# A change to a kernel

A Trainium2 kernel in raw Bass. Each change is traced through the code before it is run; then its result is given, and at the end why.

## The inputs

From the reference program:

~~~python
kernel_name = 'mk_lm_tower_d1_tok_ids256_r4_776507'
~~~

The reference program's inputs, by name, type and shape:

~~~text
x: int32 [8, 2048]
L0_tok_ple_table: float32 [32000, 512]
L0_attn_Wq_comp: float32 [64, 64]
L0_attn_Wkv_comp: float32 [64, 64]
L0_attn_Wqc: float32 [64, 48]
L0_attn_Wqr: float32 [64, 16]
L0_attn_Wkc: float32 [64, 48]
L0_attn_Wkr: float32 [64, 16]
L0_attn_Wv: float32 [64, 64]
L0_ffn_route_id: int32 [64]
L0_ffn_Wi: float32 [128, 64]
L0_ffn_bi: float32 [128]
L0_ffn_Wr: float32 [2, 16, 128, 128]
L0_ffn_br: float32 [2, 16, 128]
L0_ffn_Ws: float32 [2, 1, 128, 128]
L0_ffn_bs: float32 [2, 1, 128]
L0_ffn_Wo: float32 [64, 128]
L0_ffn_bo: float32 [64]
~~~

## The kernel

This version passes the check below. Parts that the changes do not touch are left out, as marked.

~~~python
from contextlib import ExitStack
import concourse.bass as bass
import numpy as np
from concourse import mybir
from concourse.alu_op_type import AluOpType as ALU
ACT = mybir.ActivationFunctionType
AX = mybir.AxisListType
F32 = mybir.dt.float32
F32R = mybir.dt.float32r
BF16 = mybir.dt.bfloat16
I32 = mybir.dt.int32
P = 128
D = 64
BATCH, SEQ = 8, 2048
VOCAB, HIDDEN = 32000, 512
SLICE = 3
ROPE = 16
HID, N_LAYERS, N_EXPERTS = 128, 2, 16
ROUTED = BATCH * SEQ // 64
EPS = 1e-5
TILES = SEQ // P
QB = 512
BLOCKS = SEQ // QB
TPB = QB // P
EW = N_LAYERS * HID + N_LAYERS
WOW = 96
NEG = -1e30
def attention_chunks():
    chunks = []
    for i in range(BLOCKS):
        for kt in range(0, TPB * i, 2):
            chunks.append((i, [(kt, 0, QB, 0, ""), (kt + 1, 0, QB, QB, "")]))
        k = TPB * i
        chunks.append((i, [(k, 0, 512, 0, "edge"), (k + 1, 128, 384, 512, "edge")]))
        chunks.append((i, [(k + 2, 256, 256, 0, "edge"), (k + 3, 256, 256, 256, "full+edge")]))
    return chunks
CHUNKS = attention_chunks()
NS = len(CHUNKS)
LAST = [max(n for n, ch in enumerate(CHUNKS) if ch[0] == i) for i in range(BLOCKS)]
PBUF = 3
DVE_ALONE = (5, 6)
LAG = 2
def max_pieces():
    return [(t, g) for t in range(TILES) for g in range(t // TPB + 1)]
PIECES = max_pieces()
NM = len(PIECES)
T_EVENTS = sorted(
# ... lines 48 to 51 left out
    + [(s, 1, "mT", c) for c, s in enumerate((12, 16, NS + 2, NS + 10))]
)
NT = len(T_EVENTS)
T_ORDER = [(k, c) for _, _, _, k, c in sorted((s % NS, pt, s >= NS, k, c) for s, pt, k, c in T_EVENTS)]
T_TAIL = [(k, c) for s, _, k, c in T_EVENTS if s >= NS]
MAX_AT = {10: 2, 11: 2, 13: 2, 14: 3, 15: 3}
MAX_AT.update({s: 2 for s in range(16, NS + 10)})
F_EVENTS = sorted(
    [(h // 2, h % 2, "attn", i) for i, h in enumerate((8, 16, 2, 4))]
    + [(min(h + 2 * j, 2 * NS - 1) // 2, min(h + 2 * j, 2 * NS - 1) % 2, k, c) for c, h in enumerate((19, 22, 29, 32))
       for j, k in enumerate(("x2T", "in", "mlp0", "mlp1", "out"))])
NF = len(F_EVENTS)
NF0 = 2
F_ORD = {(k, c): n for n, (_, _, k, c) in enumerate(F_EVENTS)}
F_ORD0 = {("attn", i): i for i in range(NF0)}
def tower_kernel(nc, ids, table, consts, rope, small, wi, wo, wr, ws, brt, bst, bi, bo, route, out):
    table_rows = table.rearrange("v (s d) -> (v s) d", d=D)
    out_v = out.rearrange("b (t p) d -> b p t d", p=P)
    with ExitStack() as ctx:
        def sb(name, shape, dt=F32):
            return ctx.enter_context(nc.sbuf_tensor(name, shape, dt))
        def bank(name, n=1):
            return ctx.enter_context(nc.psum_tensor(name, [P, 512 * n], F32))
        def sem(name):
            return ctx.enter_context(nc.semaphore(name))
        ident = sb("ident", [P, P])[:, :]
        conb = sb("conb", [P, 4 * P], BF16)
        identb, full_edge, edge, edge_q = conb[:, 0:P], conb[:, P:3 * P], conb[:, 2 * P:3 * P], conb[:, 3 * P:4 * P]
# ... lines 80 to 83 left out
        wi_h = sb("wi_h", [P, HID], F32R)
        wi_l = sb("wi_l", [P, HID], F32R)
        wo_sb = sb("wo_sb", [P, WOW])
        experts = sb("experts", [P, N_EXPERTS + 1, EW])
        bi_sb = sb("bi_sb", [P, 1])
# ... lines 89 to 96 left out
        G = [sb(f"G{n}", [P, TILES, D]) for n in range(2)]
# ... lines 98 to 100 left out
        XT = sb("XT", [P, QB])
        QK = sb("QK", [P, TPB, P])
        rt = sb("rt", [P, 2, TPB, 2, ROPE])
        QKs = sb("QKs", [P, TPB, 4 * D], F32R)
        QT = sb("QT", [P, QB], F32R)
        K1 = [sb(f"K1{n}", [P, SEQ], F32R) for n in range(2)]
        K2 = [sb(f"K2{n}", [P, SEQ], F32R) for n in range(2)]
        Q1 = [sb(f"Q1{n}", [P, SEQ], F32R) for n in range(2)]
        Q2 = [sb(f"Q2{n}", [P, SEQ], F32R) for n in range(2)]
        pm = [sb(f"pm{n}", [P, TPB, BLOCKS]) for n in range(2)]
        nm = [sb(f"nm{n}", [P, TPB]) for n in range(2)]
        mrow = sb("mrow", [TPB, P], F32R)
        prob_h = [sb(f"prob_h{n}", [P, 1024], F32R) for n in range(PBUF)]
        prob_l = [sb(f"prob_l{n}", [P, 1024], F32R) for n in range(PBUF)]
        prob = [sb(f"prob{n}", [P, 1024]) for n in range(2)]
# ... lines 116 to 120 left out
        YS = sb("YS", [P, QB])
# ... lines 122 to 124 left out
        H1b = sb("H1b", [P, TILES, D])
        X2s = sb("X2s", [P, TILES, P], F32R)
        X2T = sb("X2T", [P, QB], F32R)
        hid = [sb(f"hid{n}", [P, QB]) for n in range(3)]
        wexp = [sb(f"wexp{n}", [P, 2, EW]) for n in range(2)]
        O = [sb(f"O{n}", [P, TPB, D]) for n in range(2)]
        S = [bank(f"S{n}", 2) for n in range(2)]
        Y = bank("Y")
        M = bank("M")
        T = bank("T")
        F = bank("F")
# ... lines 136 to 142 left out
        hres_in = sem("hres_in")
# ... lines 144 to 155 left out
        mrow_in = sem("mrow_in")
# ... lines 157 to 162 left out
        m_full, m_free = sem("m_full"), sem("m_free")
        t_full, t_free = sem("t_full"), sem("t_free")
        f_full, f_free = sem("f_full"), sem("f_free")
        h1_done = sem("h1_done")
        h1b_ready = sem("h1b_ready")
        w_in = [sem(f"w_in{n}") for n in range(2)]
        out_dma = [sem(f"out_dma{n}") for n in range(2)]
        def due(n):
            return not isinstance(n, int) or n > 0
        def t_at(k, c, b):
            tail = (k, c) in T_TAIL
            if isinstance(b, int) and b == 0 and not tail:
                return [o for o in T_ORDER if o not in T_TAIL].index((k, c))
            n = T_ORDER.index((k, c))
            if isinstance(b, int) and b == BATCH - 1 and tail:
                n = T_TAIL.index((k, c))
            return NT * (b + tail) - len(T_TAIL) + n
        def f_at(k, c, it):
            if isinstance(it, int) and it == 0:
                return F_ORD0[k, c]
            n = F_ORD[k, c]
            if isinstance(it, int) and it == BATCH and k != "attn":
                n -= sum(1 for i in range(NF0) if F_ORD["attn", i] < n)
            return NF * it + (NF0 - NF) + n
        def piece_at(step, tail):
            s = step + NS * tail
            if s not in MAX_AT:
                return []
            first = sum(n for x, n in MAX_AT.items() if x < s)
            return list(range(first, first + MAX_AT[s]))
        def lagging(b, par, s, lag):
            return (b, par, s - lag) if s >= lag else (b - 1, 1 - par, s - lag + NS)
        def exists(b):
            return not isinstance(b, int) or 0 <= b < BATCH
        def cut(s):
            _, parts = CHUNKS[s]
            width = parts[-1][3] + parts[-1][2]
            return width, width if s in DVE_ALONE else width * 5 // 8
        def by_pool(b, s):
            return (NS - len(DVE_ALONE)) * b + sum(1 for m in range(s + 1) if m not in DVE_ALONE)
        def iteration(step_of, b, par):
            for s in range(NS):
                step_of(b, par, s)
        def run(eng, prologue, step_of):
            prologue()
            for b in (-2, -1, 0):
                iteration(step_of, b, b % 2)
            with eng.Fori(0, 3) as j:
                iteration(step_of, j * 2 + 1, 1)
                iteration(step_of, j * 2 + 2, 0)
            for b in (7, 8):
                iteration(step_of, b, b % 2)
        def on(b):
            if not isinstance(b, int):
                return True, True, True, True
            return 0 <= b < BATCH, 0 < b <= BATCH, -1 <= b < BATCH - 1, b < BATCH - 2
        block = ctx.enter_context(nc.Block())
        @block.sync
        def _(sp):
# ... lines 222 to 237 left out
            def step(b, par, s):
                attends, before, prepares, _ = on(b)
                if s == 0 and isinstance(b, int) and b == 0:
                    sp.wait_ge(ready, 4)
                if s == 13 and prepares:
                    if isinstance(b, int):
                        sp.wait_ge(gathered, 256 * (b + 2))
                    if due(b):
                        sp.wait_ge(h1b_ready, b)
                    sp.dma_start(H1[1 - par][:, :, :], G[1 - par][:, :, :]).then_inc(hres_in, 16)
                for (ev, _, k, c) in T_EVENTS:
                    if ev == s and prepares:
                        nb = b + 1
                        cols = slice(QB * c, QB * c + QB)
                        if k == "kT":
                            sp.wait_ge(t_free, t_at("kT", c, nb) + 1)
                            sp.dma_start(K2[1 - par][0:D, cols].bitcast(F32),
                                         K1[1 - par][0:D, cols].bitcast(F32)).then_inc(dup[c % 2], 16)
                        if k == "qT":
                            sp.wait_ge(t_free, t_at("qT", c, nb) + 1)
                            for dst, src in ((Q1[1 - par][0:D, cols], QT[D:P, :]), (Q1[1 - par][D:P, cols], QT[D:P, :]),
                                             (Q2[1 - par][0:D, cols], QT[0:D, :])):
                                sp.dma_start(dst.bitcast(F32), src.bitcast(F32)).then_inc(dup[c % 2], 16)
                    tail = ev - NS == s and attends
                    if (ev == s and prepares or tail) and k == "mT":
                        nb, q = (b, par) if tail else (b + 1, 1 - par)
                        sp.wait_ge(t_free, t_at("mT", c, nb) + 1)
                        sp.dma_start(Q2[q][D:D + 1, QB * c:QB * c + QB].bitcast(F32),
                                     mrow[:, :].bitcast(F32)).then_inc(mrow_in, 16)
                for (ev, _, k, c) in F_EVENTS:
                    if k == "x2T" and s == ev - 2 and before:
                        if c >= 2:
                            sp.wait_ge(f_free, f_at("mlp1", c - 2, b) + 1)
                        for r in range(2):
                            e = sp.value_load(route_e[0:1, bass.ds(8 * (b - 1) + 2 * c + r, 1)],
                                              min_val=0, max_val=N_EXPERTS)
                            sp.dma_start(wexp[c % 2][:, r, :], experts[:, bass.ds(e, 1), :].rearrange(
                                "p a n -> p (a n)")).then_inc(w_in[c % 2], 16)
                    if k == "out" and s == ev and before:
                        sp.wait_ge(f_free, f_at("out", c, b) + 1)
                        sp.dma_start(out_v[bass.ds(b - 1, 1), :, TPB * c:TPB * c + TPB, :].rearrange(
                            "a p t d -> (a p) t d"), O[c % 2][:, :, :]).then_inc(out_dma[c % 2], 16)
            run(sp, prologue, step)
            for n in range(2):
                sp.wait_ge(out_dma[n], 16 * (2 * BATCH + 1))
        @block.gpsimd
        def _(pool):
            def prologue():
                nc.gpsimd.memset(gate[:, :], 0.0)
                for n, x in enumerate((1.0 / D, EPS, -0.5)):
                    nc.gpsimd.memset(lnc[:, n:n + 1], x)
                nc.gpsimd.drain()
            def centre(n, src):
                p, st = nc.gpsimd, stat[n]
                p.tensor_tensor(st[:, 1, :], st[:, 0, :], lnc[:, 0:1].broadcast_to([P, TILES]), ALU.mult)
                p.drain()
                p.tensor_tensor(xn[n][:, :, :], src, st[:, 1, :].unsqueeze(2).broadcast_to([P, TILES, D]),
                                ALU.subtract).then_inc(ln_xc[n], 1)
            def normalise(n):
                p, st = nc.gpsimd, stat[n]
                for row, op in ((2, ALU.mult), (3, ALU.add), (4, ALU.pow)):
                    p.tensor_tensor(st[:, row + 1, :], st[:, row, :],
                                    lnc[:, row - 2:row - 1].broadcast_to([P, TILES]), op)
                    p.drain()
                p.tensor_tensor(xn[n][:, :, :], xn[n][:, :, :],
                                st[:, 5, :].unsqueeze(2).broadcast_to([P, TILES, D]), ALU.mult).then_inc(ln_x[n], 1)
            def step(b, par, s):
                attends, before, prepares, looks = on(b)
                lb, _, ls = lagging(b, par, s, 1)
                if exists(lb) and ls not in DVE_ALONE:
                    width, w = cut(ls)
                    pool.wait_ge(p_ready, NS * lb + ls + 1)
                    nc.gpsimd.tensor_tensor(prob_l[ls % PBUF][:, w:width], prob[ls % 2][:, w:width],
                                            prob_h[ls % PBUF][:, w:width].bitcast(F32),
                                            ALU.subtract).then_inc(pl_pool, 1)
                if s == 17 and looks:
                    pool.wait_ge(ln_sum[0], b + 3)
                    centre(0, G[par][:, :, :])
                if s == 19 and looks:
                    pool.wait_ge(ln_var[0], b + 3)
                    normalise(0)
                for (ev, _, k, c) in T_EVENTS:
                    if k == "proj" and ev == s and prepares:
                        nb = b + 1
                        pool.wait_ge(t_free, t_at("proj", c, nb) + 1)
                        r = QK[:, :, :].rearrange("p t (a d) -> p t a d", a=2)[:, :, :, D - ROPE:D]
                        cos, sin = (rope_sb[:, n, TPB * c:TPB * c + TPB] for n in range(2))
                        for half in range(2):
                            nc.gpsimd.tensor_tensor(rt[:, 1, :, :, half::2], r[:, :, :, 1 - half::2],
                                                    sin[:, :, :, half::2], ALU.mult)
                        nc.gpsimd.tensor_tensor(rt[:, 0], r, cos, ALU.mult).then_inc(turned, 1)
                        pool.wait_ge(turned, 4 * nb + c + 1)
                        nc.gpsimd.tensor_tensor(r, rt[:, 0], rt[:, 1], ALU.add).then_inc(roped, 1)
                if s == 2 and before:
                    pool.wait_ge(ln_sum[1], b)
                    centre(1, H1[1 - par][:, :, :])
                if s == 5 and before:
                    pool.wait_ge(ln_var[1], b)
                    normalise(1)
                if s == 1 and looks:
                    pool.wait_ge(rows_ready, b + 3)
                    if due(16 * (b + 1)):
                        pool.wait_ge(hres_in, 16 * (b + 1))
                    nc.gpsimd.tensor_tensor(gate[:, :], gate[:, :], gate[:, :], ALU.mult)
                if 1 <= s <= TILES and looks:
                    nc.gpsimd.indirect_dma_start(
                        out=G[par][:, s - 1, :], out_offset=None, in_=table_rows,
                        in_offset=bass.IndirectOffsetOnAxis(ap=rows_now[:, s - 1:s], axis=0),
                    ).then_inc(gathered, 16)
                if s == 12 and before:
                    pool.wait_ge(h1_done, 4 * b)
                    if not isinstance(b, int) or b > 1:
                        pool.wait_ge(f_free, f_at("out", 3, b - 1) + 1)
                    nc.gpsimd.tensor_tensor(H1b[:, :, :], H1[1 - par][:, :, :],
                                            bo_sb[:, :].unsqueeze(1).broadcast_to([P, TILES, D]),
                                            ALU.add).then_inc(h1b_ready, 1)
            run(pool, prologue, step)
        @block.scalar
        def _(act):
            def prologue():
                pass
            def relu(dst, src, bias):
                return nc.scalar.activation(dst, src, ACT.Relu, bias=bias)
            def step(b, par, s):
# ... lines 362 to 373 left out
                for point in range(2):
                    if point == 1 and attends:
                        if due(n - 1):
                            act.wait_ge(pl_dve, n - 1)
                            act.wait_ge(pl_pool, by_pool(b, s - 2) if s >= 2 else by_pool(b - 1, s - 2 + NS))
                        nc.scalar.activation(prob[s % 2][:, 0:width], S[s % 2][:, 0:width],
                                             ACT.Exp).then_inc(p_ready, 1)
                    lb, _, ls = lagging(b, par, s, LAG)
                    if point == 1 and exists(lb) and ls in LAST:
                        act.wait_ge(p_used, NS * lb + ls + 1)
                        nc.scalar.activation(YS[:, :], Y[:, :], ACT.Copy).then_inc(y_free, 1)
                    for (ev, pt, k, c) in T_EVENTS:
                        tail = ev - NS == s and attends
                        if pt != point or not (ev == s and prepares or tail):
                            continue
                        nb, q = (b, par) if tail else (b + 1, 1 - par)
                        act.wait_ge(t_full, t_at(k, c, nb) + 1)
                        cols = slice(QB * c, QB * c + QB)
                        if k == "xT":
# ... lines 393 to 397 left out
                        if k == "qT":
                            if due(64 * (2 * nb + (c + 1) // 2)):
                                act.wait_ge(dup[(c + 1) % 2], 64 * (2 * nb + (c + 1) // 2))
                            ins = nc.scalar.activation(QT[:, :], T[:, :], ACT.Copy)
                        if k == "mT":
                            if due(16 * (4 * nb + c)):
                                act.wait_ge(mrow_in, 16 * (4 * nb + c))
                            ins = nc.scalar.activation(mrow[:, :], T[0:TPB, 0:P], ACT.Copy, scale=-1.0)
                        ins.then_inc(t_free, 1)
                    for (ev, pt, k, c) in F_EVENTS:
                        if pt != point or ev != s or not before or k in ("attn", "out"):
                            continue
                        act.wait_ge(f_full, f_at(k, c, b) + 1)
                        if k == "x2T":
                            ins = nc.scalar.activation(X2T[:, :], F[:, :], ACT.Copy)
                        if k == "in":
                            ins = relu(hid[0][:, :], F[:, :], bi_sb[:, 0:1])
                        if k in ("mlp0", "mlp1"):
                            layer = int(k[3])
                            for r in range(2):
                                ins = relu(hid[layer + 1][:, ROUTED * r:ROUTED * r + ROUTED],
                                           F[:, ROUTED * r:ROUTED * r + ROUTED],
                                           wexp[c % 2][:, r, 2 * HID + layer:2 * HID + layer + 1])
                        ins.then_inc(f_free, 1)
                if s == 2 and prepares:
                    act.wait_ge(ln_x[0], b + 2)
                    if due(NS * b):
                        act.wait_ge(p_used, NS * b)
                    nc.scalar.activation(Xs[1 - par][:, :, 0:D], xn[0][:, :, :], ACT.Copy).then_inc(ln_h[0], 1)
                if s == 3 and before:
                    act.wait_ge(ln_xc[1], b)
# ... lines 429 to 440 left out
        def _(pe):
            def prologue():
                pe.wait_ge(load, 16 * 5)
                pe.wait_ge(ready, 2)
                nc.tensor.matmul(T[:, P:P + D], sm[:, 0:P], sm[:, 256:320], start=True, stop=True)
                nc.tensor.matmul(T[:, P + D:2 * P], sm[:, P:2 * P], sm[:, 320:384], start=True, stop=True)
                nc.tensor.matmul(T[:, 2 * P:2 * P + D], smc[:, :], sm[:, 384:448], start=True,
                                 stop=True).then_inc(folded, 1)
                pe.wait_ge(ready, 3)
            def scores(b, par, s):
                n = NS * b + s
                i, parts = CHUNKS[s]
                if due(n - 1):
                    pe.wait_ge(p_ready, n - 1)
                if s == 0:
                    for d in dup:
                        pe.wait_ge(d, 128 * (b + 1))
                    pe.wait_ge(mrow_in, 16 * (4 * b + 2))
                if s == LAST[1] + 1:
                    pe.wait_ge(mrow_in, 16 * (4 * b + 3))
                if s == LAST[2] + 1:
                    pe.wait_ge(mrow_in, 16 * (4 * b + 4))
                for kt, q0, w, col, mask in parts:
                    dst = S[s % 2][:, col:col + w]
                    qs = slice(QB * i + q0, QB * i + q0 + w)
                    ks = slice(P * kt, P * kt + P)
                    nc.tensor.matmul(dst, K1[par][:, ks], Q1[par][:, qs], start=True, stop=False)
                    ins = nc.tensor.matmul(dst, K2[par][:, ks], Q2[par][:, qs], start=False, stop=not mask)
                    if mask == "edge":
                        ins = nc.tensor.matmul(dst[:, 0:P], identb, edge, start=False, stop=True)
                    if mask == "full+edge":
                        ins = nc.tensor.matmul(dst, identb, full_edge, start=False, stop=True)
                ins.then_inc(s_full, 1)
            def values(b, par, s):
                i, parts = CHUNKS[s]
                first = s == 0 or CHUNKS[s - 1][0] != i
                pe.wait_ge(ph_ready, NS * b + s + 1)
                if s == 0:
                    pe.wait_ge(ones_in, b + 1)
                if first:
                    if due(4 * b + i):
                        pe.wait_ge(y_free, 4 * b + i)
                for low in range(2):
                    if low:
                        pe.wait_ge(pl_dve, NS * b + s + 1)
                        pe.wait_ge(pl_pool, by_pool(b, s))
                    for n, (kt, q0, w, col, _) in enumerate(parts):
                        last = s in LAST and n == len(parts) - 1 and low == 1
                        ins = nc.tensor.matmul(Y[:, q0:q0 + w], Xs[par][:, kt, :],
                                               (prob_l if low else prob_h)[s % PBUF][:, col:col + w],
                                               start=first and n == 0 and low == 0, stop=last)
                ins.then_inc(p_used, 1)
            def turn(k, c, nb, q):
                at = t_at(k, c, nb)
                if due(at):
                    pe.wait_ge(t_free, at)
                for j in range(TPB):
                    t = TPB * c + j
                    dst = T[:, P * j:P * j + P]
                    if k == "xT":
                        if j == 0 and c == 0:
                            pe.wait_ge(ln_l[0], nb + 1)
                        ins = nc.tensor.transpose(dst, Xs[q][:, t, :].bitcast(F32), ident)
                    if k == "proj":
                        if j == 0:
                            pe.wait_ge(t_free, t_at("xT", c, nb) + 1)
                        ins = nc.tensor.matmul(dst, XT[:, P * j:P * j + P], wqk[:, :], start=True, stop=True)
                    if k == "kT":
                        if j == 0:
                            pe.wait_ge(split, 4 * nb + c + 1)
                        ins = nc.tensor.transpose(dst, QKs[:, j, 2 * D:4 * D].bitcast(F32), ident)
                    if k == "qT":
                        ins = nc.tensor.transpose(dst, QKs[:, j, 0:2 * D].bitcast(F32), ident)
                if k == "mT":
                    pe.wait_ge(nm_ready, 4 * nb + c + 1)
                    ins = nc.tensor.transpose(T[0:TPB, 0:P], nm[c % 2][:, :], ident)
                ins.then_inc(t_full, 1)
            def piece(n, nb, q):
                t, g = PIECES[n]
                c = t // TPB
                if t % TPB == 0 and g == 0:
                    pe.wait_ge(dup[c % 2], 64 * (2 * nb + c // 2 + 1))
                if due(NM * nb + n):
                    pe.wait_ge(m_free, NM * nb + n)
                w = min(QB, P * (t + 1) - QB * g)
                last = g == c
                nc_w = max(w, 2 * P)
                ins = nc.tensor.matmul(M[:, 0:nc_w], Q1[q][:, P * t:P * t + P],
                                       K1[q][:, QB * g:QB * g + nc_w], start=True, stop=not last)
                if last:
                    ins = nc.tensor.matmul(M[:, w - P:w], identb, edge_q, start=False, stop=True)
                ins.then_inc(m_full, 1)
            def mlp(k, c, b):
                if due(f_at(k, c, b)):
                    pe.wait_ge(f_free, f_at(k, c, b))
                if k == "attn":
                    pe.wait_ge(y_free, 4 * b + c + 1 if c < NF0 else 4 * b + c - 3)
                    for j in range(TPB):
                        ins = nc.tensor.matmul(F[:, P * j:P * j + P], YS[:, P * j:P * j + P], wv[:, :],
                                               start=True, stop=True)
                if k == "x2T":
                    if c == 0:
                        pe.wait_ge(ln_l[1], b)
                    for j in range(TPB):
                        ins = nc.tensor.transpose(F[:, P * j:P * j + P], X2s[:, TPB * c + j, :].bitcast(F32), ident)
                if k == "in":
                    pe.wait_ge(f_free, f_at("x2T", c, b) + 1)
                    nc.tensor.matmul(F[:, :], wi_h[:, :], X2T[:, :], start=True, stop=False)
                    ins = nc.tensor.matmul(F[:, :], wi_l[:, :], X2T[:, :], start=False, stop=True)
                if k in ("mlp0", "mlp1"):
                    layer = int(k[3])
                    pe.wait_ge(f_free, f_at("in" if layer == 0 else "mlp0", c, b) + 1)
                    if layer == 0:
                        pe.wait_ge(w_in[c % 2], 32 * (2 * (b - 1) + c // 2 + 1))
                    for r in range(2):
                        cols = slice(ROUTED * r, ROUTED * r + ROUTED)
                        ins = nc.tensor.matmul(F[:, cols], wexp[c % 2][:, r, HID * layer:HID * layer + HID],
                                               hid[layer][:, cols], start=True, stop=True)
                if k == "out":
                    pe.wait_ge(f_free, f_at("mlp1", c, b) + 1)
                    for j in range(TPB):
                        ins = nc.tensor.matmul(F[:, P * j:P * j + WOW], hid[2][:, P * j:P * j + P],
                                               wo_sb[:, :], start=True, stop=True)
                ins.then_inc(f_full, 1)
            def step(b, par, s):
                attends, before, prepares, _ = on(b)
                if s == 0 and isinstance(b, int) and b == 0:
                    pe.wait_ge(ready, 4)
                if attends:
                    scores(b, par, s)
                todo = [(n, b + 1, 1 - par) for n in piece_at(s, 0)] if prepares else []
                todo += [(n, b, par) for n in piece_at(s, 1)] if attends else []
                half = (len(todo) + 1) // 2
                for point in range(2):
                    if point == 1:
                        lb, lpar, ls = lagging(b, par, s, LAG)
                        if exists(lb):
                            values(lb, lpar, ls)
                    now = todo[half:] if point else todo[:half]
                    if now:
                        piece(*now.pop(0))
                    for (ev, pt, k, c) in T_EVENTS:
                        if pt == point and ev == s and prepares:
                            turn(k, c, b + 1, 1 - par)
                        if pt == point and ev - NS == s and attends:
                            turn(k, c, b, par)
                    if now:
                        piece(*now.pop(0))
                    for (ev, pt, k, c) in F_EVENTS:
                        if pt == point and ev == s and (attends if k == "attn" and c < NF0 else before):
                            mlp(k, c, b)
            run(pe, prologue, step)
        @block.vector
        def _(dve):
# ... lines 595 to 654 left out
            def sums(n, which, src):
                nc.vector.tensor_reduce(stat[n][:, 2 * which, :], src, AX.X, ALU.add).then_inc(
                    (ln_sum if which == 0 else ln_var)[n], 1)
            def low_part(n, xs):
                nc.vector.tensor_tensor(xs[:, :, D:P], xn[n][:, :, :], xs[:, :, 0:D].bitcast(F32),
                                        ALU.subtract).then_inc(ln_l[n], 1)
            def reduce_piece(n, nb):
                t, g = PIECES[n]
                c = t // TPB
                w = min(QB, P * (t + 1) - QB * g)
                dve.wait_ge(m_full, NM * nb + n + 1)
                nc.vector.tensor_reduce(pm[c % 2][:, t % TPB, g:g + 1], M[:, 0:w], AX.X, ALU.max).then_inc(m_free, 1)
                if t % TPB == TPB - 1 and g == c:
                    nc.vector.drain()
                    nc.vector.tensor_reduce(nm[c % 2][:, :], pm[c % 2][:, :, 0:c + 1], AX.X, ALU.max).then_inc(nm_ready, 1)
                    nc.vector.drain()
            def step(b, par, s):
# ... lines 672 to 675 left out
                if s == 0 and looks and not (isinstance(b, int) and b == -2):
                    if due(256 * (b + 2)):
                        dve.wait_ge(gathered, 256 * (b + 2))
                    v.tensor_copy(rows_now[:, :], rows_all[:, bass.ds(TILES * (b + 2), TILES)]).then_inc(rows_ready, 1)
                if s == 17 and looks:
                    dve.wait_ge(gathered, 256 * (b + 3))
                    sums(0, 0, G[par][:, :, :])
                if s == 19 and looks:
                    dve.wait_ge(ln_sq[0], b + 3)
                    sums(0, 1, xn[1][:, :, :])
                todo = [(n, b + 1) for n in piece_at(s, 0)] if prepares else []
                todo += [(n, b) for n in piece_at(s, 1)] if attends else []
                half = (len(todo) + 1) // 2
                for point in range(2):
                    for one in (todo[half:] if point else todo[:half]):
                        reduce_piece(*one)
                    lb, _, ls = lagging(b, par, s, 1)
                    if point == 0 and s == 3 and prepares:
                        dve.wait_ge(ln_h[0], b + 2)
                        low_part(0, Xs[1 - par])
                    if point == 0 and exists(lb):
                        _, w = cut(ls)
                        dve.wait_ge(p_ready, NS * lb + ls + 1)
                        v.tensor_tensor(prob_l[ls % PBUF][:, 0:w], prob[ls % 2][:, 0:w],
                                        prob_h[ls % PBUF][:, 0:w].bitcast(F32),
                                        ALU.subtract).then_inc(pl_dve, 1)
                    for (ev, pt, k, c) in T_EVENTS:
                        if point == 0 or not prepares:
                            continue
                        if k == "proj" and ev + 1 == s:
# ... lines 706 to 715 left out
                            dve.wait_ge(t_full, t_at("xT", 3, b + 1) + 1)
                            v.memset(Xs[1 - par][:, :, D - 1:D].bitcast(F32), 1.0)
                            v.memset(Xs[1 - par][:, :, P - 1:P].bitcast(F32), 0.0).then_inc(ones_in, 1)
                    for (ev, pt, k, c) in F_EVENTS:
                        if pt != point or ev != s:
                            continue
                        if k == "attn" and (attends if c < NF0 else before):
                            hb, q = (b, par) if c < NF0 else (b - 1, 1 - par)
                            tiles = slice(TPB * c, TPB * c + TPB)
                            dve.wait_ge(f_full, f_at(k, c, b) + 1)
                            dve.wait_ge(hres_in, 16 * (hb + 1))
                            f = F[:, :].rearrange("p (t n) -> p t n", n=P)
# ... lines 728 to 732 left out
                            v.tensor_tensor(H1[q][:, tiles, :], att[:, :, :], H1[q][:, tiles, :],
                                            ALU.add).then_inc(h1_done, 1)
                        if k == "out" and before:
                            dve.wait_ge(f_full, f_at(k, c, b) + 1)
                            dve.wait_ge(h1b_ready, b)
                            dve.wait_ge(out_dma[c % 2], 16 * (2 * (b - 1) + c // 2 + 1))
                            f = F[:, :].rearrange("p (t n) -> p t n", n=P)
                            v.tensor_tensor(O[c % 2][:, :, :], f[:, :, 0:D], H1b[:, TPB * c:TPB * c + TPB, :],
                                            ALU.add).then_inc(f_free, 1)
                if s == 8 and before:
                    dve.wait_ge(ln_h[1], b)
                    low_part(1, X2s)
# ... lines 745 to 751 left out
_DTYPES = {"float32": F32, "int32": I32}
# ... lines 753 to 757 left out
    half = ROPE // 2
# ... lines 759 to 766 left out
def kernel(**inputs):
# ... lines 768 to 794 left out
    for name, v in arrays.items():
        v = np.ascontiguousarray(v)
        feeds[f"in_{name}"] = v
        args.append(nc.dram_tensor(f"in_{name}", v.shape, _DTYPES[v.dtype.name], kind="ExternalInput").ap())
    args.append(nc.dram_tensor("out_0", (BATCH, SEQ, D), F32, kind="ExternalOutput").ap())
# ... lines 800 to 803 left out
~~~

## The check

Each version is built for the chip and then run in the instruction-level simulator with its race detector on. The run must end, and the outputs must be finite and agree with the reference within bounds. A version can fail by a data race, a semaphore race, a deadlock, NaN or inf, wrong values, a read of memory that it has not written, or a refusal by the build. The simulator fills memory that was never written with NaN and refuses most reads of bytes that still belong to an earlier tile.

## Change 1, to the kernel above

~~~diff
--- before.py
+++ after.py
@@ -52,15 +52,21 @@
     + [(s, 1, "mT", c) for c, s in enumerate((12, 16, NS + 2, NS + 10))]
 )
 NT = len(T_EVENTS)
+T_FIRST = sorted([e for e in T_EVENTS if e[2] != "mT"] + [(15, 1, "mT", 0), (18, 1, "mT", 1)])
 T_ORDER = [(k, c) for _, _, _, k, c in sorted((s % NS, pt, s >= NS, k, c) for s, pt, k, c in T_EVENTS)]
 T_TAIL = [(k, c) for s, _, k, c in T_EVENTS if s >= NS]
 MAX_AT = {10: 2, 11: 2, 13: 2, 14: 3, 15: 3}
 MAX_AT.update({s: 2 for s in range(16, NS + 10)})
+MAX_FIRST = {13: 2, 14: 2, 16: 4, 17: 4, 18: 4, 19: 4}
+assert sum(MAX_FIRST.values()) == sum(n for s, n in MAX_AT.items() if s < NS)
 F_EVENTS = sorted(
     [(h // 2, h % 2, "attn", i) for i, h in enumerate((8, 16, 2, 4))]
     + [(min(h + 2 * j, 2 * NS - 1) // 2, min(h + 2 * j, 2 * NS - 1) % 2, k, c) for c, h in enumerate((19, 22, 29, 32))
        for j, k in enumerate(("x2T", "in", "mlp0", "mlp1", "out"))])
 NF = len(F_EVENTS)
+USES = ("x2T", "in", "mlp0", "mlp1", "out")
+F_LAST = [(1, 0, "attn", 2), (2, 0, "attn", 3)] + [(9 + 2 * j, 0, k, c) for j, k in enumerate(USES)
+                                                  for c in range(BLOCKS)]
 NF0 = 2
 F_ORD = {(k, c): n for n, (_, _, k, c) in enumerate(F_EVENTS)}
 F_ORD0 = {("attn", i): i for i in range(NF0)}
@@ -125,7 +131,7 @@
         H1b = sb("H1b", [P, TILES, D])
         X2s = sb("X2s", [P, TILES, P], F32R)
         X2T = sb("X2T", [P, QB], F32R)
-        hid = [sb(f"hid{n}", [P, QB]) for n in range(3)]
+        hid = [sb(f"hid{n}", [P, QB]) for n in range(2)]
         wexp = [sb(f"wexp{n}", [P, 2, EW]) for n in range(2)]
         O = [sb(f"O{n}", [P, TPB, D]) for n in range(2)]
         S = [bank(f"S{n}", 2) for n in range(2)]
@@ -163,6 +169,7 @@
         m_full, m_free = sem("m_full"), sem("m_free")
         t_full, t_free = sem("t_full"), sem("t_free")
         f_full, f_free = sem("f_full"), sem("f_free")
+        o_free = sem("o_free")
         h1_done = sem("h1_done")
         h1b_ready = sem("h1b_ready")
         w_in = [sem(f"w_in{n}") for n in range(2)]
@@ -172,24 +179,42 @@
         def t_at(k, c, b):
             tail = (k, c) in T_TAIL
             if isinstance(b, int) and b == 0 and not tail:
-                return [o for o in T_ORDER if o not in T_TAIL].index((k, c))
+                return [(k_, c_) for _, _, k_, c_ in T_FIRST].index((k, c))
             n = T_ORDER.index((k, c))
             if isinstance(b, int) and b == BATCH - 1 and tail:
                 n = T_TAIL.index((k, c))
             return NT * (b + tail) - len(T_TAIL) + n
+        def t_events(it):
+            return T_FIRST if isinstance(it, int) and it == -1 else T_EVENTS
+        def is_last(it):
+            return isinstance(it, int) and it == BATCH
+        def f_events(it):
+            return F_LAST if is_last(it) else F_EVENTS
+        def mlp_buffers(c, it):
+            if not is_last(it):
+                return F[:, :], X2T[:, :], hid[c % 2][:, :], wexp[c % 2][:, :, :]
+            cols = slice(QB * (c % 2), QB * (c % 2) + QB)
+            w = wexp[c][:, :, :] if c < 2 else G[c - 2][:, :, :].rearrange("p t d -> p (t d)")[
+                :, 0:2 * EW].rearrange("p (r n) -> p r n", r=2)
+            return S[c // 2][:, cols], prob_h[c // 2][:, cols], prob[c // 2][:, cols], w
         def f_at(k, c, it):
             if isinstance(it, int) and it == 0:
                 return F_ORD0[k, c]
-            n = F_ORD[k, c]
-            if isinstance(it, int) and it == BATCH and k != "attn":
-                n -= sum(1 for i in range(NF0) if F_ORD["attn", i] < n)
+            n = [(k_, c_) for _, _, k_, c_ in f_events(it)].index((k, c))
             return NF * it + (NF0 - NF) + n
-        def piece_at(step, tail):
-            s = step + NS * tail
-            if s not in MAX_AT:
-                return []
-            first = sum(n for x, n in MAX_AT.items() if x < s)
-            return list(range(first, first + MAX_AT[s]))
+        def piece_at(table, s):
+            first = sum(n for x, n in table.items() if x < s)
+            return list(range(first, first + table.get(s, 0)))
+        def pieces(b, s):
+            attends, _, prepares, _ = on(b)
+            own = piece_at(MAX_FIRST if isinstance(b, int) and b == -1 else MAX_AT, s)
+            return ([(n, b + 1, False) for n in own] if prepares else []) + (
+                [(n, b, True) for n in piece_at(MAX_AT, NS + s)] if attends else [])
+        first_banks = [M[:, :]] + [S[n][:, QB * m:QB * m + QB] for n in range(2) for m in range(2)]
+        def max_bank(n, nb):
+            if isinstance(nb, int) and nb == 0 and n < sum(MAX_FIRST.values()):
+                return first_banks[n % 5], 5
+            return M[:, :], 1
         def lagging(b, par, s, lag):
             return (b, par, s - lag) if s >= lag else (b - 1, 1 - par, s - lag + NS)
         def exists(b):
@@ -245,7 +270,7 @@
                     if due(b):
                         sp.wait_ge(h1b_ready, b)
                     sp.dma_start(H1[1 - par][:, :, :], G[1 - par][:, :, :]).then_inc(hres_in, 16)
-                for (ev, _, k, c) in T_EVENTS:
+                for (ev, _, k, c) in t_events(b):
                     if ev == s and prepares:
                         nb = b + 1
                         cols = slice(QB * c, QB * c + QB)
@@ -264,17 +289,23 @@
                         sp.wait_ge(t_free, t_at("mT", c, nb) + 1)
                         sp.dma_start(Q2[q][D:D + 1, QB * c:QB * c + QB].bitcast(F32),
                                      mrow[:, :].bitcast(F32)).then_inc(mrow_in, 16)
-                for (ev, _, k, c) in F_EVENTS:
+                for (ev, _, k, c) in f_events(b):
                     if k == "x2T" and s == ev - 2 and before:
-                        if c >= 2:
+                        if is_last(b):
+                            if c == 2:
+                                sp.wait_ge(hres_in, 16 * BATCH)
+                        elif c >= 2:
                             sp.wait_ge(f_free, f_at("mlp1", c - 2, b) + 1)
                         for r in range(2):
                             e = sp.value_load(route_e[0:1, bass.ds(8 * (b - 1) + 2 * c + r, 1)],
                                               min_val=0, max_val=N_EXPERTS)
-                            sp.dma_start(wexp[c % 2][:, r, :], experts[:, bass.ds(e, 1), :].rearrange(
+                            sp.dma_start(mlp_buffers(c, b)[3][:, r, :], experts[:, bass.ds(e, 1), :].rearrange(
                                 "p a n -> p (a n)")).then_inc(w_in[c % 2], 16)
                     if k == "out" and s == ev and before:
-                        sp.wait_ge(f_free, f_at("out", c, b) + 1)
+                        if is_last(b):
+                            sp.wait_ge(o_free, c + 1)
+                        else:
+                            sp.wait_ge(f_free, f_at("out", c, b) + 1)
                         sp.dma_start(out_v[bass.ds(b - 1, 1), :, TPB * c:TPB * c + TPB, :].rearrange(
                             "a p t d -> (a p) t d"), O[c % 2][:, :, :]).then_inc(out_dma[c % 2], 16)
             run(sp, prologue, step)
@@ -316,7 +347,7 @@
                 if s == 19 and looks:
                     pool.wait_ge(ln_var[0], b + 3)
                     normalise(0)
-                for (ev, _, k, c) in T_EVENTS:
+                for (ev, _, k, c) in t_events(b):
                     if k == "proj" and ev == s and prepares:
                         nb = b + 1
                         pool.wait_ge(t_free, t_at("proj", c, nb) + 1)
@@ -382,7 +413,7 @@
                     if point == 1 and exists(lb) and ls in LAST:
                         act.wait_ge(p_used, NS * lb + ls + 1)
                         nc.scalar.activation(YS[:, :], Y[:, :], ACT.Copy).then_inc(y_free, 1)
-                    for (ev, pt, k, c) in T_EVENTS:
+                    for (ev, pt, k, c) in t_events(b):
                         tail = ev - NS == s and attends
                         if pt != point or not (ev == s and prepares or tail):
                             continue
@@ -404,20 +435,21 @@
                                 act.wait_ge(mrow_in, 16 * (4 * nb + c))
                             ins = nc.scalar.activation(mrow[:, :], T[0:TPB, 0:P], ACT.Copy, scale=-1.0)
                         ins.then_inc(t_free, 1)
-                    for (ev, pt, k, c) in F_EVENTS:
+                    for (ev, pt, k, c) in f_events(b):
                         if pt != point or ev != s or not before or k in ("attn", "out"):
                             continue
                         act.wait_ge(f_full, f_at(k, c, b) + 1)
+                        bank, x2t, h, w = mlp_buffers(c, b)
                         if k == "x2T":
-                            ins = nc.scalar.activation(X2T[:, :], F[:, :], ACT.Copy)
+                            ins = nc.scalar.activation(x2t, bank, ACT.Copy)
                         if k == "in":
-                            ins = relu(hid[0][:, :], F[:, :], bi_sb[:, 0:1])
+                            ins = relu(h, bank, bi_sb[:, 0:1])
                         if k in ("mlp0", "mlp1"):
                             layer = int(k[3])
                             for r in range(2):
-                                ins = relu(hid[layer + 1][:, ROUTED * r:ROUTED * r + ROUTED],
-                                           F[:, ROUTED * r:ROUTED * r + ROUTED],
-                                           wexp[c % 2][:, r, 2 * HID + layer:2 * HID + layer + 1])
+                                cols = slice(ROUTED * r, ROUTED * r + ROUTED)
+                                ins = relu(h[:, cols], bank[:, cols],
+                                           w[:, r, 2 * HID + layer:2 * HID + layer + 1])
                         ins.then_inc(f_free, 1)
                 if s == 2 and prepares:
                     act.wait_ge(ln_x[0], b + 2)
@@ -520,19 +552,21 @@
                 c = t // TPB
                 if t % TPB == 0 and g == 0:
                     pe.wait_ge(dup[c % 2], 64 * (2 * nb + c // 2 + 1))
-                if due(NM * nb + n):
-                    pe.wait_ge(m_free, NM * nb + n)
+                bank, since = max_bank(n, nb)
+                if due(NM * nb + n - since + 1):
+                    pe.wait_ge(m_free, NM * nb + n - since + 1)
                 w = min(QB, P * (t + 1) - QB * g)
                 last = g == c
                 nc_w = max(w, 2 * P)
-                ins = nc.tensor.matmul(M[:, 0:nc_w], Q1[q][:, P * t:P * t + P],
+                ins = nc.tensor.matmul(bank[:, 0:nc_w], Q1[q][:, P * t:P * t + P],
                                        K1[q][:, QB * g:QB * g + nc_w], start=True, stop=not last)
                 if last:
-                    ins = nc.tensor.matmul(M[:, w - P:w], identb, edge_q, start=False, stop=True)
+                    ins = nc.tensor.matmul(bank[:, w - P:w], identb, edge_q, start=False, stop=True)
                 ins.then_inc(m_full, 1)
             def mlp(k, c, b):
-                if due(f_at(k, c, b)):
+                if due(f_at(k, c, b)) and not (is_last(b) and k != "attn"):
                     pe.wait_ge(f_free, f_at(k, c, b))
+                bank, x2t, h, w = mlp_buffers(c, b)
                 if k == "attn":
                     pe.wait_ge(y_free, 4 * b + c + 1 if c < NF0 else 4 * b + c - 3)
                     for j in range(TPB):
@@ -542,34 +576,34 @@
                     if c == 0:
                         pe.wait_ge(ln_l[1], b)
                     for j in range(TPB):
-                        ins = nc.tensor.transpose(F[:, P * j:P * j + P], X2s[:, TPB * c + j, :].bitcast(F32), ident)
+                        ins = nc.tensor.transpose(bank[:, P * j:P * j + P], X2s[:, TPB * c + j, :].bitcast(F32), ident)
                 if k == "in":
                     pe.wait_ge(f_free, f_at("x2T", c, b) + 1)
-                    nc.tensor.matmul(F[:, :], wi_h[:, :], X2T[:, :], start=True, stop=False)
-                    ins = nc.tensor.matmul(F[:, :], wi_l[:, :], X2T[:, :], start=False, stop=True)
+                    nc.tensor.matmul(bank, wi_h[:, :], x2t, start=True, stop=False)
+                    ins = nc.tensor.matmul(bank, wi_l[:, :], x2t, start=False, stop=True)
                 if k in ("mlp0", "mlp1"):
                     layer = int(k[3])
                     pe.wait_ge(f_free, f_at("in" if layer == 0 else "mlp0", c, b) + 1)
                     if layer == 0:
-                        pe.wait_ge(w_in[c % 2], 32 * (2 * (b - 1) + c // 2 + 1))
+                        pe.wait_ge(w_in[c % 2], 64 * BATCH if is_last(b) else 32 * (2 * (b - 1) + c // 2 + 1))
                     for r in range(2):
                         cols = slice(ROUTED * r, ROUTED * r + ROUTED)
-                        ins = nc.tensor.matmul(F[:, cols], wexp[c % 2][:, r, HID * layer:HID * layer + HID],
-                                               hid[layer][:, cols], start=True, stop=True)
+                        ins = nc.tensor.matmul(bank[:, cols], w[:, r, HID * layer:HID * layer + HID],
+                                               h[:, cols], start=True, stop=True)
                 if k == "out":
                     pe.wait_ge(f_free, f_at("mlp1", c, b) + 1)
                     for j in range(TPB):
-                        ins = nc.tensor.matmul(F[:, P * j:P * j + WOW], hid[2][:, P * j:P * j + P],
+                        ins = nc.tensor.matmul(bank[:, P * j:P * j + WOW], h[:, P * j:P * j + P],
                                                wo_sb[:, :], start=True, stop=True)
                 ins.then_inc(f_full, 1)
             def step(b, par, s):
                 attends, before, prepares, _ = on(b)
                 if s == 0 and isinstance(b, int) and b == 0:
                     pe.wait_ge(ready, 4)
+                    pe.wait_ge(m_free, sum(MAX_FIRST.values()))
                 if attends:
                     scores(b, par, s)
-                todo = [(n, b + 1, 1 - par) for n in piece_at(s, 0)] if prepares else []
-                todo += [(n, b, par) for n in piece_at(s, 1)] if attends else []
+                todo = [(n, nb, par if left else 1 - par) for n, nb, left in pieces(b, s)]
                 half = (len(todo) + 1) // 2
                 for point in range(2):
                     if point == 1:
@@ -579,14 +613,14 @@
                     now = todo[half:] if point else todo[:half]
                     if now:
                         piece(*now.pop(0))
-                    for (ev, pt, k, c) in T_EVENTS:
+                    for (ev, pt, k, c) in t_events(b):
                         if pt == point and ev == s and prepares:
                             turn(k, c, b + 1, 1 - par)
                         if pt == point and ev - NS == s and attends:
                             turn(k, c, b, par)
-                    if now:
-                        piece(*now.pop(0))
-                    for (ev, pt, k, c) in F_EVENTS:
+                    for one in now:
+                        piece(*one)
+                    for (ev, pt, k, c) in f_events(b):
                         if pt == point and ev == s and (attends if k == "attn" and c < NF0 else before):
                             mlp(k, c, b)
             run(pe, prologue, step)
@@ -663,7 +697,7 @@
                 c = t // TPB
                 w = min(QB, P * (t + 1) - QB * g)
                 dve.wait_ge(m_full, NM * nb + n + 1)
-                nc.vector.tensor_reduce(pm[c % 2][:, t % TPB, g:g + 1], M[:, 0:w], AX.X, ALU.max).then_inc(m_free, 1)
+                nc.vector.tensor_reduce(pm[c % 2][:, t % TPB, g:g + 1], max_bank(n, nb)[0][:, 0:w], AX.X, ALU.max).then_inc(m_free, 1)
                 if t % TPB == TPB - 1 and g == c:
                     nc.vector.drain()
                     nc.vector.tensor_reduce(nm[c % 2][:, :], pm[c % 2][:, :, 0:c + 1], AX.X, ALU.max).then_inc(nm_ready, 1)
@@ -683,12 +717,11 @@
                 if s == 19 and looks:
                     dve.wait_ge(ln_sq[0], b + 3)
                     sums(0, 1, xn[1][:, :, :])
-                todo = [(n, b + 1) for n in piece_at(s, 0)] if prepares else []
-                todo += [(n, b) for n in piece_at(s, 1)] if attends else []
+                todo = pieces(b, s)
                 half = (len(todo) + 1) // 2
                 for point in range(2):
-                    for one in (todo[half:] if point else todo[:half]):
-                        reduce_piece(*one)
+                    for n, nb, _ in (todo[half:] if point else todo[:half]):
+                        reduce_piece(n, nb)
                     lb, _, ls = lagging(b, par, s, 1)
                     if point == 0 and s == 3 and prepares:
                         dve.wait_ge(ln_h[0], b + 2)
@@ -699,7 +732,7 @@
                         v.tensor_tensor(prob_l[ls % PBUF][:, 0:w], prob[ls % 2][:, 0:w],
                                         prob_h[ls % PBUF][:, 0:w].bitcast(F32),
                                         ALU.subtract).then_inc(pl_dve, 1)
-                    for (ev, pt, k, c) in T_EVENTS:
+                    for (ev, pt, k, c) in t_events(b):
                         if point == 0 or not prepares:
                             continue
                         if k == "proj" and ev + 1 == s:
@@ -716,7 +749,7 @@
                             dve.wait_ge(t_full, t_at("xT", 3, b + 1) + 1)
                             v.memset(Xs[1 - par][:, :, D - 1:D].bitcast(F32), 1.0)
                             v.memset(Xs[1 - par][:, :, P - 1:P].bitcast(F32), 0.0).then_inc(ones_in, 1)
-                    for (ev, pt, k, c) in F_EVENTS:
+                    for (ev, pt, k, c) in f_events(b):
                         if pt != point or ev != s:
                             continue
                         if k == "attn" and (attends if c < NF0 else before):
@@ -736,9 +769,9 @@
                             dve.wait_ge(f_full, f_at(k, c, b) + 1)
                             dve.wait_ge(h1b_ready, b)
                             dve.wait_ge(out_dma[c % 2], 16 * (2 * (b - 1) + c // 2 + 1))
-                            f = F[:, :].rearrange("p (t n) -> p t n", n=P)
+                            f = mlp_buffers(c, b)[0].rearrange("p (t n) -> p t n", n=P)
                             v.tensor_tensor(O[c % 2][:, :, :], f[:, :, 0:D], H1b[:, TPB * c:TPB * c + TPB, :],
-                                            ALU.add).then_inc(f_free, 1)
+                                            ALU.add).then_inc(o_free if is_last(b) else f_free, 1)
                 if s == 8 and before:
                     dve.wait_ge(ln_h[1], b)
                     low_part(1, X2s)
~~~

### Trace

1. Hunks, in order.
 - Constants: `T_FIRST`, `MAX_FIRST`, `F_LAST` are new tables for the first preparing iteration (b=-1) and the last one (b=8).
 - `hid` goes from three buffers to two. Semaphore `o_free` is new.
 - Helpers: `t_at` indexes `T_FIRST` for batch 0; `f_at` indexes `f_events`; `mlp_buffers` gives F, or S halves, `prob_h`, `prob`, `wexp`/`G`; `pieces` and `max_bank` are new.
 - SP: events by iteration, expert DMA destinations, `hres_in` and `o_free` waits.
 - Pool: event list only.
 - ACT: MLP operands through `mlp_buffers`, in-place hidden buffer.
 - PE: piece banks and waits, MLP operands, dropped `f_free` wait in the last iteration, a new `m_free` wait at b=0, piece loop.
 - DVE: max reads `max_bank`, piece list, output add reads the new bank and increments `o_free`.

2. Counts of the piece tables. NS=20, LAST=[1,5,11,19]. PIECES has 4+8+12+16=40. `MAX_AT` below step 20 gives 2+2+2+3+3+8=20; `MAX_FIRST` gives 2+2+16=20, so the assert holds. Pieces 0-3 fall at steps 13-14, 4-11 at 16-17, 12-19 at 18-19, and piece 20 at step 0 of b=0, since `piece_at(MAX_AT, 20)` starts at 20. No piece starts before its old step (c=0 was 10, c=1 was 13, c=2 was 16), so its `dup` wait is met no later than it was.

3. Five banks at b=-1. Piece n uses `first_banks[n % 5]`; the wait is `m_free >= n-4`. For n=5 that is 1, meaning piece 0 has left bank M; for n=19 it is 15, meaning pieces 0..14. The bank is free each time, and each entry is one 512-column fp32 bank, so PE writing one bank meets DVE only on another. DVE waits `m_full >= n+1` and reads through the same `max_bank(n, nb)`. Piece 20 waits 20 and uses M. Scores of b=0 reuse S: `pe.wait_ge(m_free, sum(MAX_FIRST.values()))` =20 stands before `scores(0,0,0)`. No Exp touches S in b=-1, where `attends` is False. Closed.

4. Do `mT` events still find their input? mT0 at (15,1) needs `nm_ready` 1, from piece 3 at step 14. mT1 at (18,1) needs 2, from piece 11, reduced at step 17 point 1. PE has issued pieces 0-11 before both. `nm[0]` is next written after piece 23, whose `m_full` follows the mT0 transpose in PE order, and the skill's TensorE page says matmuls complete in program order. `mrow` is guarded: ACT waits `mrow_in` 16 before mT1, and SP issues that DMA at step 15. Scores at b=0 wait 32, matching two DMAs.

5. `t_at` for batch 0: PE, ACT and SP walk `T_FIRST` in list order and the index is taken from that list. Could a kT or qT lie in the tail and upset the length? Scores at step 0 wait `dup` at 128*(b+1), which needs every kT and qT of the batch earlier, so only mT2 and mT3 are tail; the list has NT-2 entries, and the events of iteration b=0 start at NT-2 as the formula says.

6. Can PE and DVE block each other at steps 16-19? Each point now has two pieces. PE does piece, T events, piece; DVE does both reduces, then the split at step `ev + 1` point 1. A kT in exactly that step and point would wait `split` while DVE waits the second piece. The kT and proj steps are in left-out lines, so this cannot be settled. mT1, the printed T event there, depends only on step 17. The other PE waits there are on `t_free`, raised by ACT, whose printed copies do not wait on maxima.

7. Two hidden buffers in ordinary iterations. Use of `hid[c % 2]`: half-steps are c0 19..27, c1 22..30, c2 29..37, c3 32..39. "in" of c2 at 31 follows "out" of c0 at 27; c3's 34 follows c1's 30. c0 and c1 overlap but use different buffers. In place: ACT writes h after `f_full` of both matmuls that read h, and PE reads again after `f_free`. Closed.

8. `f_at` at b=8. Through b=7 the count is 2+7*24=170; the formula gives 24*8+2-24=170. attn2, attn3 are 170, 171; x2T 172+c; in 176+c; mlp0 180+c; mlp1 184+c; out 188+c. `f_free`: DVE raises 171 and 172, then only ACT raises it, in list order. "in" waits 173+c, mlp0 177+c, mlp1 181+c, "out" 185+c. Could an x2T increment come before attn3's? x2T waits `ln_l[1]`=8, which rests on the sums over H1 after attn3. The out increments go to `o_free`, one producer, waits 1..4, so they do not mix with ACT's.

9. S banks at b=8 without the `f_free` wait. Each c has its own bank, and within c each overwrite waits for the reader (step 8). Before x2T, PE runs `values` for chunk 19 of b=7 at step 1, which waits `ph_ready` 160 and both `pl_` counts; those follow the Exp reads of S. PE and the readers thus never share a bank.

10. `prob_h[0..1]` (F32R, as X2T was) and `prob[0..1]` (F32, as hid was) hold 1024 columns, two c each. Their last readers are `values` and the two subtractions. PE waited for the subtractions, completes `values` before x2T, and ACT writes after x2T's `f_full`. Closed.

11. Expert weights. EW=258, so 516 of G's 1024 columns; the view is in bounds and float32. SP waits `hres_in` 128 for c=2: eight copies, b=-1..6, so all DMA reads of G are done. Gathers ended, as DVE waited `gathered` 2304 at b=6. DVE sums and Pool centring of G ended at b=6; the later x and LN chain, and the `f_free` waits for outputs of b=7, lie behind them. `wexp[0]` and `wexp[1]` were last read before out c2 and c3 of b=7, whose `f_free` SP waited. PE waits `64 * BATCH`=512: eight iterations of 2*2*16 per parity, a full total, so the skill's warning about shared DMA semaphores is respected.

12. Output at b=8, step 17. DVE c=0 waits `out_dma[0]` 240; c=2 waits 256, needing out DMA c=0, which SP issues after `o_free` 1, before waiting for 2. No cycle: c=0 and c=1 precede. H1b is rewritten by Pool after `f_free` 170 and DVE waits `h1b_ready` 8. SP's final 272 agrees with one prologue increment of 16, though the prologue is left out.

13. Names. `bank` is local in ACT `step`, PE `piece` and `mlp`, and the allocator function is used only earlier. ACT's local `w` and `h` could shadow left-out names, but the printed uses take `width`. A left-out use of `hid[2]` is not visible.

14. The riskiest new access is the S banks lent to maxima and to the last MLP; the `m_free` 20 wait and the `ph_ready`/`ln_l` chain close it. What stays open is the unseen kT placement of step 6, a possible hang. No printed line fails, so a pass is forecast.

Verdict before the run: it passes the check (chance of passing: 86 in 100).

### Result

The version passed the check.

## Why change 1 passed

A near version failed with a data race:

~~~text
PsumBankConflict: PSUM bank conflict (core 0): PE WRITE(S0) and the earlier DVE READ(S0) both use PSUM bank 0, partitions 0-31, and nothing orders them: the earlier instruction is DVE instruction #73 and engine PE is only synchronized with DVE instructions through #70.
Prior Instruction I-6034 : DVE TensorReduce wait:S[m_full]>=17 out=[dt.float32@pm0_set+5:[[16, 128], [1, 1]]] in=[dt.float32@S0_set:[[1024, 128], [1, 512]]] op=AluOpType.max axis=AxisListType.X  update:S[m_free]++1
[cut]
~~~

From that version to this one:

~~~diff
--- before.py
+++ after.py
@@ -601,4 +601,5 @@
                 if s == 0 and isinstance(b, int) and b == 0:
                     pe.wait_ge(ready, 4)
+                    pe.wait_ge(m_free, sum(MAX_FIRST.values()))
                 if attends:
                     scores(b, par, s)
~~~

The weakest place is the hand-over of the S banks from the first batch's maxima to its scores. `first_banks[n % 5]` sends piece 16 to the first half of S0, and 17, 18 and 19 to the rest of S0 and S1. Piece 19 waits only for `m_free` 15, which covers pieces 0 to 14. Then `scores(0,0,0)` writes S[0]; with n=0 its `p_ready` wait is skipped, and its `mrow_in` 32 needs maxima only through piece 11. The line that closes the gap is `pe.wait_ge(m_free, sum(MAX_FIRST.values()))`: 20 is reached only after all twenty reductions.

The near version lacks only that line. Its message names a DVE TensorReduce on S0 with `S[m_full]>=17`, which is piece 16, against a PE write of S0, with PE synchronized only through an earlier DVE instruction. The rule is in the message, and the PSUM page of the Trainium skill states it too: two engines may not be in one bank and quadrant unordered.

In the last iteration each `c` has its own bank, and PE's waits on both `pl_` counts in `values` follow the last Exp. Expert DMAs into G wait for `hres_in` 128. The near fault on a chip: not run.

The trace in hindsight. The forecast was right. Step 3 decided it: the counts 15 and 20 and the line before `scores(0,0,0)` are correct, and step 14 names the same place. Step 4 is false in "PE has issued pieces 0-11 before both": before mT0 at step 15 PE has issued only pieces 0 to 3, which are all that mT0 needs, and pieces 4 to 11 follow at steps 16 and 17, before mT1. Step 6 is false in "The other PE waits there are on `t_free`": at steps 16 to 19 every piece after piece 4 also waits `m_free`, raised by DVE, and pieces 4 and 12 wait `dup` at 64 and 128, raised by SP's DMAs. The pass settles that step's open kT placement, which rested on left-out lines: no deadlock occurs in the simulator. It also settles step 13's doubt about an unseen `hid[2]`, and step 12's assumed prologue increment of 16 is consistent with the run ending.

To carry over. When PSUM banks are lent to an earlier phase in rotation, check that the next owner waits for the last reader of every lent bank: the rotation's own wait, here `m_free` 15 of 20, leaves the final round uncovered.
